# A change to a kernel

A Trainium2 kernel in raw Bass. Each change is traced through the code before it is run; then its result is given, and at the end why.

## The inputs

The reference program's inputs, by name, type and shape:

~~~text
x: float32 [32, 64, 256]
ctx_512: float32 [32, 1601, 128]
L0_xattn_Wq: float32 [256, 256]
L0_xattn_bq: float32 [256]
L0_xattn_Wk: float32 [128, 256]
L0_xattn_bk: float32 [256]
L0_xattn_Wv: float32 [128, 256]
L0_xattn_bv: float32 [256]
L0_xattn_Wo: float32 [256, 256]
L0_xattn_bo: float32 [256]
L0_attn_w_qkv: float32 [256, 768]
L0_ffn_gate_w: float32 [8, 256]
L0_ffn_rms_w: float32 [256]
L0_ffn_W1: float32 [8, 704, 256]
L0_ffn_W2: float32 [8, 704, 256]
L0_ffn_W3: float32 [8, 256, 704]
L1_xattn_Wq: float32 [256, 256]
L1_xattn_Wkv: float32 [512, 128]
L1_xattn_Wo: float32 [256, 256]
L1_attn_W_in: float32 [1024, 256]
L1_attn_W_out: float32 [256, 512]
L1_attn_conv_w_fwd: float32 [512, 4]
L1_attn_conv_b_fwd: float32 [512]
L1_attn_Wx_fwd: float32 [96, 512]
L1_attn_Wdt_fwd: float32 [512, 64]
L1_attn_bdt_fwd: float32 [512]
L1_attn_A_log_fwd: float32 [512, 16]
L1_attn_D_fwd: float32 [512]
L1_attn_conv_w_rev: float32 [512, 4]
L1_attn_conv_b_rev: float32 [512]
L1_attn_Wx_rev: float32 [96, 512]
L1_attn_Wdt_rev: float32 [512, 64]
L1_attn_bdt_rev: float32 [512]
L1_attn_A_log_rev: float32 [512, 16]
L1_attn_D_rev: float32 [512]
L1_ffn_wi_w: float32 [1024, 256]
L1_ffn_wo_w: float32 [256, 1024]
L1_ffn_lora_As: float32 [8, 16, 256]
L1_ffn_lora_Bs: float32 [8, 1024, 16]
L1_ffn_top_k_indices: int32 [2]
L1_ffn_top_k_values: float32 [2]
~~~

## The kernel

This version passes the check below. Parts that the changes do not touch are left out, as marked.

~~~python
import concourse.bass as bass
from concourse import mybir
from concourse.alu_op_type import AluOpType as ALU
from contextlib import ExitStack
F32 = mybir.dt.float32
F32R = mybir.dt.float32r
U32 = mybir.dt.uint32
I32 = mybir.dt.int32
ACT = mybir.ActivationFunctionType
AX = mybir.AxisListType
ds = bass.ds
P = 128
B, LQ, D = 32, 64, 256
LKV, DC = 1601, 128
H, DH = 16, 16
TOK = B * LQ
NT = TOK // P
KD = D // P
NB = 512
NBLK = TOK // NB
TPB = NB // P
# ... lines 22 to 25 left out
NE, DE = 8, 704
# ... lines 27 to 33 left out
DI, NS, KC, R = 512, 16, 4, 64
CI = DI // P
# ... lines 36 to 39 left out
    def sb(name, shape, dt=F32):
        return ctx.enter_context(nc.sbuf_tensor(name, shape, dt))
    def ps(name, shape, dt=F32):
        return ctx.enter_context(nc.psum_tensor(name, shape, dt))
    def sem(name):
        s = ctx.enter_context(nc.semaphore(name))
        sem.taken.append(s)
        return s
    sem.taken = []
# ... lines 49 to 61 left out
def layer_norm(nc, tag, x_sb, xnT, ident, rms=None, rows=None, loads=None):
    UT = 4
    with ExitStack() as ctx:
        sb, ps, sem = alloc(nc, ctx)
# ... lines 66 to 178 left out
    sb, ps, sem = alloc(nc, ctx)
# ... lines 180 to 199 left out
        for n, (c, blk) in enumerate(parts):
# ... lines 201 to 209 left out
        for n, (c, blk) in enumerate(parts):
# ... lines 211 to 213 left out
def cross_attention(nc, tag, x_sb, ident, x_sel, pair_mask, ctxT, wq, wk, wv, wo, bq, bv, bo):
# ... lines 215 to 254 left out
    ORDER = PROLOGUE + [op for s in range(STEPS) for op in step_ops(s)] + [("P", STEPS - 1), ("S", B - 1), ("W", B // 2 - 1)]
    AT = {op: n for n, op in enumerate(ORDER)}
    READS = {"act": 0, "dve": 0}
    READ = []
# ... lines 259 to 262 left out
    with ExitStack() as ctx:
        sb, ps, sem = alloc(nc, ctx)
# ... lines 265 to 334 left out
        bias = sb(f"{tag}_bias", [P, D])
# ... lines 336 to 338 left out
        const_done = sem(f"{tag}_const_done")
# ... lines 340 to 343 left out
        act_free = sem(f"{tag}_act_free")
        dve_free = sem(f"{tag}_dve_free")
        max_done = sem(f"{tag}_max_done")
        score_ready = [sem(f"{tag}_score_ready{ph}") for ph in range(2)]
        exp_done = sem(f"{tag}_exp_done")
# ... lines 349 to 352 left out
        def bank(op):
            return misc_ps[:, AT[op] % NMB, :]
        def last_maximum(b, n):
            return max((("M", b, n, j) for j in range(QUADS)), key=lambda op: AT[op])
        def made(e, op):
            e.wait_ge(misc_ready, AT[op] + 1)
        def read_out(e, op):
            reader, n = READ[AT[op]]
            e.wait_ge(act_free if reader == "act" else dve_free, n)
# ... lines 362 to 369 left out
        def _(pe):
            def open_bank(op):
                if AT[op] >= NMB:
                    read_out(pe, ORDER[AT[op] - NMB])
                return bank(op)
# ... lines 375 to 418 left out
            def spread_sums(op):
                b = op[1]
                dst = open_bank(op)
# ... lines 422 to 424 left out
            def project_out(op):
                dst = open_bank(op)
# ... lines 427 to 431 left out
            def weigh(op):
                s = op[1]
                g = s % NG
                dst = open_bank(op)
# ... lines 436 to 438 left out
                for h, i in enumerate(mine):
                    for r in range(GROUPS):
                        c, half = r // 2, r % 2
# ... lines 442 to 448 left out
            def scores(s):
# ... lines 450 to 463 left out
                def score(n, strips):
                    h, c = parts[n]
                    for j in strips:
                        rows = slice(j * 32, (j + 1) * 32)
# ... lines 468 to 526 left out
        def _(act):
# ... lines 528 to 536 left out
            def keep_values(op):
                g = op[1] % NG
                rows, n = slice(0, keys(tiles(g)[0])), len(tiles(g))
# ... lines 540 to 550 left out
            for s in range(STEPS):
                u, g = divmod(s, NG)
                rows, n = slice(0, keys(tiles(g)[0])), len(tiles(g)) * 2 * P
# ... lines 554 to 606 left out
        def _(dve):
# ... lines 608 to 626 left out
            HALF = GROUPS * LQ // 2
            def invert(op, half):
                read_out(dve, op)
                of = slice(half * HALF, (half + 1) * HALF)
# ... lines 631 to 639 left out
            def gather(op):
                b, g = divmod(op[1], NG)
                total = u_sb[:, b % 2, :, :].rearrange("p r q -> p (r q)")
                made(dve, op)
                if g == 0:
                    nc.vector.tensor_copy(total, bank(op)[:, 0:GROUPS * LQ]).then_inc(dve_free, 1)
                else:
                    read_out(dve, ("P", op[1] - 1))
                    nc.vector.tensor_tensor(total, bank(op)[:, 0:GROUPS * LQ], total, ALU.add).then_inc(dve_free, 1)
# ... lines 649 to 686 left out
def self_attention(nc, x_sb, ident, a):
    QUADS = 4
    HEAD_PAIRS = D // (2 * DH)
    HALF = HEAD_PAIRS // 2
    VB = 3
    with ExitStack() as ctx:
        sb, ps, sem = alloc(nc, ctx)
# ... lines 694 to 733 left out
        x_done = sem("s_x_done")
        block = open_block(nc, ctx, sem)
        FOLDS = 3
        def tokens(t):
            return slice(t * P, (t + 1) * P)
# ... lines 739 to 745 left out
        def _(pool):
            def add_up(t):
                pool.wait_ge(probs_done, t + 1)
                if t > 0:
                    pool.wait_ge(sums_done, t)
                w = probs[:, t % 2, :, :, :].rearrange("p n s k -> p (n s) k")
                nc.gpsimd.tensor_tensor(folded[:, :, 0:32], w[:, :, 0:32], w[:, :, 32:64], ALU.add).then_inc(fold_done, 1)
                pool.wait_ge(fold_done, FOLDS * t + 1)
                nc.gpsimd.tensor_tensor(folded[:, :, 0:16], folded[:, :, 0:16], folded[:, :, 16:32], ALU.add
                                        ).then_inc(fold_done, 1)
                pool.wait_ge(fold_done, FOLDS * t + 2)
                nc.gpsimd.tensor_tensor(folded[:, :, 0:8], folded[:, :, 0:8], folded[:, :, 8:16], ALU.add
                                        ).then_inc(fold_done, 1)
# ... lines 759 to 770 left out
        def _(pe):
            def project(t):
                if t > 0:
                    pe.wait_ge(kept, t)
                for c in range(2 * KD):
                    for k in range(KD):
                        ins = nc.tensor.matmul(qk_ps[:, c, :], w_sb[:, k, c * P:(c + 1) * P], xnT[:, k, tokens(t)],
                                               start=k == 0, stop=k == KD - 1)
                ins.then_inc(qk_done, 1)
                if t > 0:
                    pe.wait_ge(v_done, t)
                for k in range(KD):
                    ins = nc.tensor.matmul(value_ps[:, 0:D], xnT[:, k, tokens(t)], w_sb[:, k, 2 * D:3 * D],
                                           start=k == 0, stop=k == KD - 1)
                ins.then_inc(value_done, 1)
            def scores(t):
# ... lines 787 to 789 left out
                for c in range(KD):
                    for s in range(2):
                        for j in range(QUADS):
                            rows = slice(j * 32, (j + 1) * 32)
# ... lines 794 to 798 left out
            def turn(t):
                pe.wait_ge(probs_done, t + 1)
                for half in range(2):
                    if t + half > 0:
                        pe.wait_ge(pT_done, 2 * t + half)
                    for i in range(HALF):
                        ins = nc.tensor.transpose(
                            pT_ps[:, i, :], probs[:, t % 2, half * HALF + i, :, :].rearrange("p s k -> p (s k)"),
                            ident[:, :])
                    ins.then_inc(trans_done, 1)
# ... lines 809 to 834 left out
        def _(act):
            def keep(t):
# ... lines 837 to 839 left out
                for h in range(2):
                    nc.scalar.activation(qz[:, t % 2, :, h, :],
                                         qk_ps[:, 0:KD, :].rearrange("p c (s q) -> p (c s) q", q=LQ), ACT.Copy,
                                         scale=mask[:, h:h + 1])
# ... lines 844 to 876 left out
        def _(dve):
# ... lines 878 to 889 left out
            def divide(t):
# ... lines 891 to 901 left out
                for s in range(2):
                    for h in range(2):
                        own = rows_of(h)
# ... lines 905 to 918 left out
        sb, ps, sem = alloc(nc, ctx)
# ... lines 920 to 940 left out
        sb, ps, inner_sem = alloc(nc, ctx)
# ... lines 942 to 969 left out
def route(nc, ctx, x_sb, ident, a, w1, w2, w3, rms_w, prob, slot, block_expert, slot_rows,
          rms_in, w_in, zeroed, zero_out, scattered):
    sb, ps, sem = alloc(nc, ctx)
    xnT = normed(nc, ctx, "m")
    rows = sb("m_rows", [P, NT, D])
# ... lines 975 to 1006 left out
    first = sb("m_first", [P, NT, NE])
# ... lines 1008 to 1014 left out
    before = sb("m_before", [P, NE, NT])
# ... lines 1016 to 1119 left out
def expert_blocks(nc, ctx, ident, w1, w2, w3, rms_w, block_expert, slot_rows, slot_out, w_in, scattered, stored):
    sb, ps, sem = alloc(nc, ctx)
    HN = DE // 2
    rows = sb("m_block_rows", [P, 2, D])
    yT = sb("m_yT", [P, 2, KD, P])
    gate = sb("m_gate", [P, 2, HN])
# ... lines 1126 to 1134 left out
    rows_turned = sem("m_rows_turned")
# ... lines 1136 to 1142 left out
    out_done = sem("m_out_done")
# ... lines 1144 to 1147 left out
    def steps(engine, step):
# ... lines 1149 to 1158 left out
    def _(sp):
# ... lines 1160 to 1162 left out
        def step(pair, j, b):
            n = pair * 2 + j
            if exists(b, 2):
                sp.wait_ge(rows_turned, n + 1)
                load(pair * 2 + 2, j)
            sp.wait_ge(out_done, n + 1)
            sp.dma_start(slot_out.rearrange("(b p) d -> b p d", p=P)[ds(n, 1), :, :].rearrange("b p d -> p (b d)"),
                         out[:, j, :]).then_inc(stored[j], 16)
# ... lines 1171 to 1174 left out
    def _(pe):
        def turn_rows(pair, j):
            n = pair * 2 + j
            pe.wait_ge(rows_in[j], pair * 16 + 16)
            pe.wait_ge(yT_done, n)
            for c in range(KD):
                ins = nc.tensor.transpose(yT_ps[:, c * P:(c + 1) * P], rows[:, j, c * P:(c + 1) * P], ident[:, :])
            ins.then_inc(rows_turned, 1)
# ... lines 1183 to 1195 left out
        def step(pair, j, b):
            n = pair * 2 + j
            pe.wait_ge(h_done, n + 1)
            pe.wait_ge(hT_done, n * 2)
            for c in range(EC):
                m = ELAST if c == EC - 1 else P
                ins = nc.tensor.transpose(hT_ps[0:m, c // CB, c % CB * P:(c % CB + 1) * P],
                                          h[:, :, :].rearrange("p a n -> p (a n)")[:, c * P:c * P + m], ident[:, :])
                if c in (CB - 1, EC - 1):
                    ins.then_inc(h_turned, 1)
            if exists(b, 1):
                products(pair + (1 if j else 0), 1 - j)
            if exists(b, 2):
                turn_rows(pair + 1, j)
            e = pe.value_load(block_expert[0:1, ds(n, 1)], min_val=0, max_val=NE - 1)
            pe.wait_ge(hT_done, n * 2 + 2)
            pe.wait_ge(out_done, n)
            for c in range(EC):
                m = ELAST if c == EC - 1 else P
                ins = nc.tensor.matmul(out_ps[:, 0:D], hT[0:m, c, :],
                                       w3[0:m, ds(e, 1), c, :].rearrange("p e n -> p (e n)"),
                                       start=c == 0, stop=c == EC - 1)
            ins.then_inc(out_made, 1)
# ... lines 1219 to 1224 left out
    def _(act):
        def take_rows(n, j):
            act.wait_ge(rows_turned, n + 1)
# ... lines 1228 to 1230 left out
        def silu(n):
            act.wait_ge(up_done, n + 1)
            act.wait_ge(h_done, n)
            nc.scalar.activation(gate[:, :, :], up_ps[:, :, 0:HN], ACT.Silu).then_inc(gate_done, 1)
        def step(pair, j, b):
            n = pair * 2 + j
            act.wait_ge(h_turned, n * 2 + 1)
            act.wait_ge(out_made, n)
            nc.scalar.activation(hT[:, 0:CB, :].rearrange("p c n -> p (c n)"), hT_ps[:, 0, :], ACT.Copy
                                 ).then_inc(hT_done, 1)
            if exists(b, 1):
                silu(n + 1)
            if exists(b, 2):
                take_rows(n + 2, j)
# ... lines 1245 to 1247 left out
        steps(act, step)
    @block.vector
    def _(dve):
        def hidden(n):
            dve.wait_ge(gate_done, n + 1)
            dve.wait_ge(h_turned, n * 2)
            nc.vector.tensor_tensor(h[:, :, :], mul_ps[:, :, 0:HN], gate[:, :, :], ALU.mult).then_inc(h_done, 1)
        def step(pair, j, b):
            n = pair * 2 + j
            dve.wait_ge(h_turned, n * 2 + 2)
            dve.wait_ge(out_made, n)
            nc.vector.tensor_copy(hT[:, CB, :], hT_ps[:, 1, 0:P])
            nc.vector.tensor_copy(hT[0:ELAST, CB + 1, :], hT_ps[0:ELAST, 1, P:2 * P]).then_inc(hT_done, 1)
            if exists(b, 1):
                hidden(n + 1)
            dve.wait_ge(out_made, n + 1)
            if b is None or b > 1:
                dve.wait_ge(stored[j], pair * 16)
            nc.vector.tensor_copy(out[:, j, :], out_ps[:, 0:D]).then_inc(out_done, 1)
        hidden(0)
        steps(dve, step)
def mamba(nc, x_sb, ident, a):
    with ExitStack() as ctx:
        sb, _, outer_sem = alloc(nc, ctx)
# ... lines 1272 to 1289 stand in the diff
    with ExitStack() as ctx:
# ... lines 1291 to 1296 stand in the diff
            sp.dma_start(win[:, :, :], a["b_win"]).then_inc(w_in, 16)
            sp.dma_start(wout[:, :, :], a["b_wout"]).then_inc(dir_in, 16)
            for d, tag in enumerate("fr"):
                sp.dma_start(wx[:, d, :, :], a[f"b{tag}_wx"]).then_inc(dir_in, 16)
                sp.dma_start(wdt[:, d, :], a[f"b{tag}_wdt"]).then_inc(dir_in, 16)
                sp.dma_start(vecs[:, d, :, :], a[f"b{tag}_vecs"]).then_inc(dir_in, 16)
                sp.dma_start(a_log[:, d, :, :], a[f"b{tag}_a_log"]).then_inc(dir_in, 16)
        layer_norm(nc, "ln_b", x_sb, xnT, ident, loads=loads)
        x_ps = ps("b_x_ps", [P, 2, NB])
        z_ps = ps("b_z_ps", [P, 2, NB])
        dbl_ps = ps("b_dbl_ps", [ROWS, 2, NB])
        zeroed = sem("b_zeroed")
        x_done = sem("b_x_done")
# ... lines 1310 to 1319 left out
        def _(sp):
            with sp.Fori(0, NBLK) as blk:
                for d in range(2):
                    tokens = ds(blk * NB, NB)
                    sp.wait_ge(rows_done, blk * 2 + d + 3)
                    sp.dma_start(b_rows[d, :, tokens], xdbl[R:R + NS, d, tokens]).then_inc(rows_out, 16)
            sp.wait_ge(rows_out, NBLK * 2 * 16)
        @block.tensor
        def _(pe):
            pe.wait_ge(w_in, 16)
            pe.wait_ge(dir_in, 16 * DIR_LOADS)
# ... lines 1331 to 1356 left out
        def _(act):
            act.wait_ge(zeroed, 1)
            def silu(blk, c):
                for d in range(2):
                    act.wait_ge(conv_step, blk * (CI * 2 * KC) + (c * 2 * KC + 2 * (KC - 1) + d + 1))
                    t = xc[:, d, c, ds(blk * NB, NB)]
                    nc.scalar.activation(t, t, ACT.Silu).then_inc(xc_done, 1)
            def take_rows(blk):
                for d in range(2):
                    act.wait_ge(dbl_done, blk * 2 + d + 1)
                    nc.scalar.activation(xdbl[:, d, ds(blk * NB, NB)], dbl_ps[:, d, :], ACT.Copy).then_inc(rows_done, 1)
            def input_block(blk, first=False):
                for c in range(CI):
                    act.wait_ge(x_done, blk * CI + (c + 1))
                    if not first or c > 1:
                        act.wait_ge(conv_step, blk * (CI * 2 * KC) + (c - 1) * 2 * KC)
# ... lines 1373 to 1375 left out
                    nc.scalar.activation(zs[:, c, ds(blk * NB, NB)], z_ps[:, c % 2, :], ACT.Silu).then_inc(z_moved, 1)
                    if c > 0:
                        silu(blk, c - 1)
                    elif not first:
                        silu(blk - 1, CI - 1)
                    if c == CI - 1 and not first:
                        take_rows(blk - 1)
            input_block(0, first=True)
            with act.Fori(1, NBLK) as blk:
                input_block(blk)
            silu(NBLK - 1, CI - 1)
            take_rows(NBLK - 1)
        @block.vector
        def _(dve):
            nc.vector.memset(xpad[:, :, :, 0:KC - 1], 0.0)
            nc.vector.memset(xpad[:, :, :, KC - 1 + LQ:], 0.0).then_inc(zeroed, 1)
            def convolve(blk, c):
                dve.wait_ge(x_moved, blk * CI + (c + 3))
                for tap in range(KC):
                    for d in range(2):
                        out = by_sequence(xc[:, d, c, ds(blk * NB, NB)])
                        off = KC - 1 - tap + KC - 1 if d else tap
                        window = xpad[:, c % 2, :, off:off + LQ]
                        if tap == 0:
                            ins = nc.vector.tensor_scalar(out, window, vecs[:, d, c, 0:1], vecs[:, d, c, KC:KC + 1],
                                                          ALU.mult, ALU.add)
                        else:
                            dve.wait_ge(conv_step, blk * (CI * 2 * KC) + (c * 2 * KC + 2 * (tap - 1) + d + 1))
                            ins = nc.vector.scalar_tensor_tensor(out, window, vecs[:, d, c, tap:tap + 1], out,
                                                                 ALU.mult, ALU.add)
                        ins.then_inc(conv_step, 1)
            dve.wait_ge(dir_in, 16 * DIR_LOADS)
            for c in range(CI):
                convolve(0, c)
            with dve.Fori(1, NBLK) as blk:
                for c in range(CI):
                    convolve(blk, c)
# ... lines 1413 to 1431 stand in the diff
    decay_ps = ps("b_decay_ps", [P, 2, NB])
    a_done = sem("b_a_done")
# ... lines 1434 to 1458 stand in the diff
        return p // NBLK, p % NBLK
    def inside(p):
# ... lines 1461 to 1615 stand in the diff
            for c in range(CI):
                ins = nc.vector.tensor_scalar(diag[:, d, c, :], ident[:, :], vecs[:, d, c, KC + 2:KC + 3], None, ALU.mult)
# ... lines 1618 to 1686 stand in the diff
        sb, ps, sem = alloc(nc, ctx)
        xnT = normed(nc, ctx, "f")
        wi = sb("f_wi", [P, KD, FF])
        wo = sb("f_wo", [P, CF, D])
        wk = sb("f_wk", [P, TOPK, KD, FF])
        lora_a = sb("f_lora_a", [RANK, TOPK, D])
        lora_b = sb("f_lora_b", [RANK, TOPK, FF])
        index = sb("f_index", [1, TOPK], I32)
        value = sb("f_value", [P, TOPK])
        i_in = sem("f_i_in")
        w_in = sem("f_w_in")
        lora_in = sem("f_lora_in")
        def loads(sp):
            sp.dma_start(index[:, :], a["f_index"]).then_inc(i_in, 16)
# ... lines 1701 to 1704 left out
            for k in range(TOPK):
                e = sp.value_load(index[0:1, k:k + 1], min_val=0, max_val=NE - 1)
# ... lines 1707 to 1710 left out
        layer_norm(nc, "ln_f", x_sb, xnT, ident, loads=loads)
# ... lines 1712 to 1724 left out
        out_ps = ps("f_out_ps", [P, TPB, NB])
# ... lines 1726 to 1740 left out
        x_done = sem("f_x_done")
# ... lines 1742 to 1744 left out
        def part(blk):
            return slice(blk * NB, (blk + 1) * NB)
        @block.tensor
        def _(pe):
# ... lines 1749 to 1757 left out
            with pe.Fori(0, NBLK) as blk:
# ... lines 1759 to 1770 left out
                pe.wait_ge(x_done, blk * TPB + TPB)
                for c in range(CF):
                    pe.wait_ge(h_lo_done, blk * CF + c + 3)
                    for i in range(TPB):
                        rows = slice(i * P, (i + 1) * P)
# ... lines 1776 to 1780 left out
        def _(act):
            def split_x(blk):
                nc.scalar.activation(x_hi[:, :, part(blk)], xnT[:, :, part(blk)], ACT.Copy).then_inc(x_hi_done, 1)
            split_x(0)
            for n, (k, c, cols) in enumerate(LORA):
                act.wait_ge(wk_done, n + 1)
                nc.scalar.activation(wk_hi[:, k, c, cols], wk[:, k, c, cols], ACT.Copy).then_inc(wk_hi_done, 1)
            act.wait_ge(w_in, 48)
            nc.scalar.activation(wo_hi[:, :, :], wo[:, :, :], ACT.Copy).then_inc(wo_hi_done, 1)
            for blk in range(1, NBLK):
                split_x(blk)
            def split_h(blk, c):
                act.wait_ge(h_done, blk * CF + c + 3)
                act.wait_ge(h_used, blk * CF + c + 1)
                nc.scalar.activation(h_hi[:, c, :], h[:, c % 2, :], ACT.Copy).then_inc(h_hi_done, 1)
# ... lines 1796 to 1804 left out
        def _(dve):
            def split_x(blk):
                dve.wait_ge(x_hi_done, blk + 1)
                nc.vector.tensor_tensor(x_lo[:, :, part(blk)], xnT[:, :, part(blk)], x_hi[:, :, part(blk)].bitcast(F32),
                                        ALU.subtract).then_inc(x_lo_done, 1)
# ... lines 1810 to 1832 left out
            with dve.Fori(0, NBLK) as blk:
# ... lines 1834 to 1847 left out
                for i in range(TPB):
                    x_t = x_sb[:, ds(blk * TPB + i, 1), :].rearrange("p a d -> p (a d)")
                    nc.vector.tensor_tensor(x_t, out_ps[:, i, 0:D], x_t, ALU.add).then_inc(x_done, 1)
def program(nc, a, out):
    with ExitStack() as ctx:
        sb, ps, sem = alloc(nc, ctx)
        x_sb = sb("x", [P, NT, D])
        ident = sb("ident", [P, P])
# ... lines 1856 to 1947 left out
~~~

## The check

Each version is built for the chip and then run in the instruction-level simulator with its race detector on. The run must end, and the outputs must be finite and agree with the reference within bounds. A version can fail by a data race, a semaphore race, a deadlock, NaN or inf, wrong values, a read of memory that it has not written, or a refusal by the build. The simulator fills memory that was never written with NaN and refuses most reads of bytes that still belong to an earlier tile. The race detector takes semaphore waits and drains, with what follows from them, as order. Queue order serves between TensorE's matmuls and transposes, except in the row-tile case below; on another engine it does not order a compute instruction's write after an earlier compute instruction's read, whatever the distance. It also counts as data races, when nothing orders them, two engines on one PSUM bank and 32-partition quadrant, reads included; two matmuls from different row tiles of one tiling mode into one bank and quadrant; and two Pool instructions in which different Q7 cores both read or both write the same 16 partitions, the cores being counted from each operand's start partition. A wait on an engine's compute instruction covers its earlier compute instructions. Most reads of SBUF or PSUM bytes last written under another tensor's name are refused, padding included.

## Change 1, to the kernel above

~~~diff
--- before.py
+++ after.py
@@ -1272,18 +1272,17 @@
         zs = sb("b_zs", [P, CI, TOK])
         xc = sb("b_xc", [P, 2, CI, TOK])
         xdbl = sb("b_xdbl", [R + 2 * NS, 2, TOK])
-        wx = sb("b_wx", [P, 2, CI, R + 2 * NS])
         wdt = sb("b_wdt", [R, 2, DI])
         wout = sb("b_wout", [P, CI, D])
         vecs = sb("b_vecs", [P, 2, CI, KC + 3])
         a_log = sb("b_a_log", [P, 2, CI, NS])
         b_rows = nc.dram_tensor("b_b_rows", (2, NS, TOK), F32, kind="Internal").ap()
         dir_in = outer_sem("b_dir_in")
-        project(nc, x_sb, ident, a, zs, xc, xdbl, wx, wdt, wout, vecs, a_log, b_rows, dir_in)
+        project(nc, x_sb, ident, a, zs, xc, xdbl, wdt, wout, vecs, a_log, b_rows, dir_in)
         recur(nc, ctx, outer_sem, x_sb, ident, zs, xc, xdbl, wdt, wout, vecs, a_log, b_rows)
 def by_sequence(ap):
     return ap.rearrange("p (s l) -> p s l", l=LQ)
-def project(nc, x_sb, ident, a, zs, xc, xdbl, wx, wdt, wout, vecs, a_log, b_rows, dir_in):
+def project(nc, x_sb, ident, a, zs, xc, xdbl, wdt, wout, vecs, a_log, b_rows, dir_in):
     SEQ = NB // LQ
     DIR_LOADS = 9
     ROWS = R + 2 * NS
@@ -1291,6 +1290,7 @@
         sb, ps, sem = alloc(nc, ctx)
         xnT = normed(nc, ctx, "b")
         win = sb("b_win", [P, KD, 2 * DI])
+        wx = sb("b_wx", [P, 2, CI, R + 2 * NS])
         xpad = sb("b_xpad", [P, 2, SEQ, PADL])
         w_in = sem("b_win_in")
         def loads(sp):
@@ -1413,19 +1413,22 @@
 def recur(nc, ctx, outer_sem, x_sb, ident, zs, xc, xdbl, wdt, wout, vecs, a_log, b_rows):
     sb, ps, sem = alloc(nc, ctx)
     PASSES = 2 * NBLK
-    TPH = TPB // 2
-    BY_ACT = TPB - 1
-    PARTS = NS * BY_ACT + 1
-    a_neg = sb("b_a_neg", [P, 2, CI, NS])
+    STATES = PASSES * NS
+    FIRST = 2
+    CAP = 80.0
+    TURNED = (1, 0, 3, 2)
+    READ = (0, 3, 2)
+    SUMMED = 1
+    OH = D // 2
+    a_neg = a_log
     diag = sb("b_diag", [P, 2, CI, P])
-    table = sb("b_table", [P, 1])
-    dt = sb("b_dt", [P, CI, NB])
+    dt = sb("b_dt", [P, 2, CI, NB])
     dtx = sb("b_dtx", [P, CI, NB])
     b_all = sb("b_b_all", [P, 2, NB])
     c_turned = sb("b_c_turned", [P, 2, NT, NS])
-    drive = sb("b_drive", [P, 2, CI, NB])
+    drive = sb("b_drive", [P, 3, 2, NB])
     state = sb("b_state", [P, 2, CI, NB])
-    read = sb("b_read", [P, BY_ACT, DI])
+    read = sb("b_read", [P, len(READ), DI])
     total = sb("b_total", [P, DI])
     acc_ps = ps("b_acc_ps", [P, CI, NB])
     turn_ps = ps("b_turn_ps", [P, 2, NB])
@@ -1434,25 +1437,22 @@
     const_done = sem("b_const_done")
     b_in = [sem(f"b_b_in{j}") for j in range(2)]
     step_done = sem("b_step_done")
-    abs_done = sem("b_abs_done")
+    raw_done = sem("b_raw_done")
+    cap_done = sem("b_cap_done")
+    excess_done = sem("b_excess_done")
     exp_done = sem("b_exp_done")
-    soft_done = sem("b_soft_done")
-    relu_done = sem("b_relu_done")
+    log_done = sem("b_log_done")
     dt_done = sem("b_dt_done")
     dtx_done = sem("b_dtx_done")
-    rows_turned = sem("b_rows_turned")
-    c_done = sem("b_c_done")
     edge_done = sem("b_edge_done")
     decay_done = sem("b_decay_done")
     drive_done = sem("b_drive_done")
     state_done = sem("b_state_done")
     turn_done = sem("b_turn_done")
-    read_done = sem("b_read_done")
-    total_done = sem("b_total_done")
+    act_free = sem("b_act_free")
+    dve_free = sem("b_dve_free")
     acc_done = sem("b_acc_done")
     y_done = sem("b_y_done")
-    out_done = sem("b_out_done")
-    x_done = sem("b_x_done")
     sem.taken.extend(outer_sem.taken)
     block = open_block(nc, ctx, sem)
     def direction(p):
@@ -1461,155 +1461,269 @@
         return slice(0, LQ - 1) if direction(p)[0] else slice(1, LQ)
     def tokens(p):
         return slice(direction(p)[1] * NB, (direction(p)[1] + 1) * NB)
-    def c_of(p, n, i):
+    def scratch(q):
+        return state[:, q, :, :] if q < FIRST else xc[:, 0, :, 0:NB]
+    def extra(k):
+        p, n = divmod(k, NS)
+        if n == 0 or n >= NS - 3:
+            return ("skip", 0 if n == 0 else n - (NS - 4))
+        if p == 0:
+            return None
+        steps, outs = ((1, 2, 11, 12), 3) if p == 1 else ((1, 2, 3, 4), 5)
+        if n in steps:
+            return ("step", p + 1, steps.index(n)) if p + 1 < PASSES else None
+        if outs <= n < outs + 2 * TPB:
+            return ("out", p - 1) + divmod(n - outs, 2)
+        return None
+    def softplus_at(p):
+        return ((13, 14), (13, 14), (14, 14, 14, 14), 14, (15, 15)) if p == 1 else ((5, 6), (7, 8), (8, 9, 10, 11), 12, (14, 14))
+    USES = [("rows", d) for d in range(2)]
+    for k in range(STATES):
+        USES += [("tile", k, i) for i in TURNED]
+        if extra(k) is not None and extra(k)[0] != "skip":
+            USES.append(extra(k))
+    USES += [("out", PASSES - 1, i, h) for i in range(TPB) for h in range(2)]
+    AT = {use: n for n, use in enumerate(USES)}
+    READS = {"act": 0, "dve": 0}
+    READ_AT = {}
+    for use in USES:
+        by = "dve" if use[0] == "out" or use[0] == "tile" and use[2] == SUMMED else "act"
+        READS[by] += 1
+        READ_AT[use] = (by, READS[by])
+    SUMS = []
+    for k in range(STATES):
+        if k > 0:
+            SUMS.append(("read", k - 1, 2))
+        if k > 0 and k % NS == 0:
+            SUMS.append(("total", k // NS - 1))
+        SUMS += [("read", k, 0), ("read", k, 1)]
+    SUMS += [("read", STATES - 1, 2), ("total", PASSES - 1)]
+    SUM_AT = {s: n + 1 for n, s in enumerate(SUMS)}
+    def bank(use):
+        return turn_ps[:, AT[use] % 2, :]
+    def made(e, use):
+        e.wait_ge(turn_done, AT[use] + 1)
+    def read_out(e, use):
+        by, n = READ_AT[use]
+        e.wait_ge(act_free if by == "act" else dve_free, n)
+    def c_of(k, i):
+        p, n = divmod(k, NS)
         d, blk = direction(p)
         return c_turned[:, d, blk * TPB + i, n:n + 1]
-    STATES = [(p, n) for p in range(PASSES) for n in range(NS)]
     @block.sync
     def _(sp):
-        for k, (p, n) in enumerate(STATES):
+        for k in range(STATES):
+            p, n = divmod(k, NS)
             if k >= 2:
-                sp.wait_ge(drive_done, (k - 1) * CI)
+                sp.wait_ge(drive_done, (k - 1) * 2)
             sp.dma_start(b_all[:, k % 2, :], b_rows[direction(p)[0], n:n + 1, tokens(p)].rearrange("n t -> (n t)")
                          .partition_broadcast(P)).then_inc(b_in[k % 2], 16)
     @block.tensor
     def _(pe):
-        pe.wait_ge(const_done, 1)
+        def open_bank(use):
+            if AT[use] >= 2:
+                read_out(pe, USES[AT[use] - 2])
+            return bank(use)
+        def step(q, c, dst):
+            d = direction(q)[0]
+            return nc.tensor.matmul(dst, wdt[:, d, c * P:(c + 1) * P], xdbl[0:R, d, tokens(q)], start=True, stop=True)
         def turn_rows():
             own = slice(R, R + 2 * NS)
             for d in range(2):
+                dst = open_bank(("rows", d))
                 for t in range(NT):
-                    ins = nc.tensor.transpose(turn_ps[:, d, t * 2 * NS:(t + 1) * 2 * NS], xdbl[own, d, t * P:(t + 1) * P],
+                    ins = nc.tensor.transpose(dst[:, t * 2 * NS:(t + 1) * 2 * NS], xdbl[own, d, t * P:(t + 1) * P],
                                               ident[own, own])
-            ins.then_inc(rows_turned, 1)
+                ins.then_inc(turn_done, 1)
         def turn(k, i):
-            if i == 0:
-                pe.wait_ge(state_done, (k + 1) * CI)
-            if i >= 2:
-                pe.wait_ge(read_done, k * BY_ACT + i - 1)
-            elif k > 0 and i == 0:
-                pe.wait_ge(read_done, k * BY_ACT)
-            elif k > 0:
-                pe.wait_ge(total_done, k)
+            dst = open_bank(("tile", k, i))
             for c in range(CI):
-                ins = nc.tensor.transpose(turn_ps[:, i % 2, c * P:(c + 1) * P], state[:, k % 2, c, i * P:(i + 1) * P],
-                                          ident[:, :])
+                ins = nc.tensor.transpose(dst[:, c * P:(c + 1) * P], state[:, k % 2, c, i * P:(i + 1) * P], ident[:, :])
             ins.then_inc(turn_done, 1)
-        def add_up(i, part):
+        def add_up(i, part, first=False):
             for c in range(CI):
                 ins = nc.tensor.matmul(acc_ps[:, c, i * P:(i + 1) * P], part[:, c * P:(c + 1) * P], ident[:, :],
-                                       start=False, stop=True, skip_group_check=True)
+                                       start=first, stop=True, skip_group_check=True)
             ins.then_inc(acc_done, 1)
-        def gather(k, i):
-            pe.wait_ge(read_done, k * BY_ACT + i + 1)
-            add_up(i, read[:, i, :])
-        def output(p):
+        def gather(k, r):
+            p, n = divmod(k, NS)
+            if n == 0 and r == 0:
+                if p > 0:
+                    pe.wait_ge(y_done, p * CI)
+                else:
+                    pe.wait_ge(raw_done, FIRST * CI)
+            read_out(pe, ("tile", k, READ[r]))
+            add_up(READ[r], read[:, r, :], first=n == 0 and r == 0)
+        def add_total(p):
+            read_out(pe, ("tile", (p + 1) * NS - 1, SUMMED))
+            add_up(SUMMED, total)
+        def output(use):
+            _, p, i, h = use
             d, blk = direction(p)
-            for i in range(TPB):
-                for c in range(CI):
-                    t = blk * TPB + i
-                    ins = nc.tensor.matmul(turn_ps[:, i // TPH, i % TPH * D:(i % TPH + 1) * D],
-                                           xc[:, d, c, t * P:(t + 1) * P], wout[:, c, :], start=c == 0, stop=c == CI - 1)
-                if i % TPH == TPH - 1:
-                    ins.then_inc(out_done, 1)
-        for p in range(PASSES):
-            d, blk = direction(p)
+            t = blk * TPB + i
+            dst = open_bank(use)
+            pe.wait_ge(y_done, (p + 1) * CI)
             for c in range(CI):
-                if p > 0:
-                    pe.wait_ge(y_done, (p - 1) * CI + c + 1)
-                nc.tensor.matmul(acc_ps[:, c, :], wdt[:, d, c * P:(c + 1) * P], xdbl[0:R, d, tokens(p)],
-                                 start=True, stop=True).then_inc(step_done, 1)
-            if p > 0:
-                output(p - 1)
+                ins = nc.tensor.matmul(dst[:, 0:OH], xc[:, d, c, t * P:(t + 1) * P], wout[:, c, h * OH:(h + 1) * OH],
+                                       start=c == 0, stop=c == CI - 1)
+            ins.then_inc(turn_done, 1)
+        def besides(k):
+            use = extra(k)
+            p = k // NS
+            if use is None:
+                return
+            if use[0] == "skip":
+                c = use[1]
+                nc.tensor.matmul(acc_ps[:, c, :], diag[:, direction(p)[0], c, :], xc[:, direction(p)[0], c, tokens(p)],
+                                 start=False, stop=True, skip_group_check=True)
+            elif use[0] == "step":
+                step(use[1], use[2], open_bank(use)).then_inc(turn_done, 1)
             else:
-                turn_rows()
+                output(use)
+        pe.wait_ge(const_done, 1)
+        for q in range(FIRST):
             for c in range(CI):
-                pe.wait_ge(relu_done, p * CI + c + 1)
-                nc.tensor.matmul(acc_ps[:, c, :], diag[:, d, c, :], xc[:, d, c, tokens(p)], start=True, stop=True)
-            if p > 0:
-                pe.wait_ge(x_done, p * 2)
-            else:
-                pe.wait_ge(c_done, 1)
-            for n in range(NS):
-                k = p * NS + n
-                turn(k, 0)
-                turn(k, 1)
-                if n > 0:
-                    gather(k - 1, 2)
-                turn(k, 2)
-                gather(k, 0)
-                turn(k, 3)
-                gather(k, 1)
-            gather((p + 1) * NS - 1, 2)
-            pe.wait_ge(total_done, (p + 1) * NS)
-            add_up(BY_ACT, total)
-        pe.wait_ge(y_done, PASSES * CI)
-        output(PASSES - 1)
+                if q > 0:
+                    pe.wait_ge(raw_done, c + 1)
+                step(q, c, acc_ps[:, c, :]).then_inc(step_done, 1)
+        turn_rows()
+        for k in range(STATES):
+            pe.wait_ge(state_done, (k + 1) * CI)
+            turn(k, 1)
+            turn(k, 0)
+            if k > 0:
+                gather(k - 1, 2)
+            if k > 0 and k % NS == 0:
+                add_total(k // NS - 1)
+            turn(k, 3)
+            turn(k, 2)
+            gather(k, 0)
+            besides(k)
+            gather(k, 1)
+        gather(STATES - 1, 2)
+        add_total(PASSES - 1)
+        for i in range(TPB):
+            for h in range(2):
+                output(("out", PASSES - 1, i, h))
     @block.scalar
     def _(act):
-        def make_decay(p, n, c):
-            q = (p * NS + n) * CI + c
+        def make_decay(k, c):
+            p, n = divmod(k, NS)
+            q = k * CI + c
             if n == 0:
                 act.wait_ge(dt_done, p * CI + c + 1)
+            if n == 0 and direction(p)[1] == 0 and c < 2:
+                act.wait_ge(edge_done, direction(p)[0] * 2 + c + 1)
             if q >= 2:
                 act.wait_ge(state_done, q - 1)
             nc.scalar.activation(by_sequence(decay_ps[:, c % 2, :])[:, :, inside(p)],
-                                 by_sequence(dt[:, c, :])[:, :, inside(p)], ACT.Exp,
+                                 by_sequence(dt[:, p % 2, c, :])[:, :, inside(p)], ACT.Exp,
                                  scale=a_neg[:, direction(p)[0], c, n:n + 1]).then_inc(decay_done, 1)
-        def read_tile(p, n, i):
-            k = p * NS + n
-            act.wait_ge(turn_done, k * TPB + i + 1)
+        def read_tile(k, r):
+            use = ("tile", k, READ[r])
+            made(act, use)
             if k > 0:
-                act.wait_ge(acc_done, p * PARTS + (n - 1) * BY_ACT + i + 1 if n > 0 else p * PARTS)
-            nc.scalar.activation(read[:, i, :], turn_ps[:, i % 2, :], ACT.Copy, scale=c_of(p, n, i)).then_inc(read_done, 1)
-        nc.scalar.activation(a_neg[:, :, :, :], a_log[:, :, :, :], ACT.Exp).then_inc(a_done, 1)
-        for p in range(PASSES):
-            d, blk = direction(p)
-            if p > 0:
-                act.wait_ge(drive_done, p * NS * CI)
-            bias = vecs[:, d, :, KC + 1:KC + 2]
+                act.wait_ge(acc_done, SUM_AT["read", k - 1, r])
+            nc.scalar.activation(read[:, r, :], bank(use), ACT.Copy, scale=c_of(k, READ[r])).then_inc(act_free, 1)
+        def keep_step(q, c, src):
+            return nc.scalar.activation(dt[:, q % 2, c, :], src, ACT.Identity, bias=vecs[:, direction(q)[0], c, KC + 1:KC + 2])
+        def exponential(q, c):
+            act.wait_ge(excess_done, q * CI + c + 1)
+            nc.scalar.activation(scratch(q)[:, c, :], scratch(q)[:, c, :], ACT.Exp).then_inc(exp_done, 1)
+        def logarithm(q, c):
+            act.wait_ge(exp_done, q * CI + c + 1)
+            nc.scalar.activation(scratch(q)[:, c, :], scratch(q)[:, c, :], ACT.Ln, bias=1.0).then_inc(log_done, 1)
+        def besides(k):
+            use = extra(k - 1) if k > 0 else None
+            if use is not None and use[0] == "step":
+                made(act, use)
+                keep_step(use[1], use[2], bank(use)).then_inc(act_free, 1)
+            p, n = divmod(k, NS)
+            if p > 0 and p + 1 < PASSES:
+                _, _, exps, logs, _ = softplus_at(p)
+                for c in range(CI):
+                    if exps[c] == n:
+                        exponential(p + 1, c)
+                if logs == n:
+                    for c in range(CI):
+                        logarithm(p + 1, c)
+        nc.scalar.activation(a_neg[:, :, :, :], a_neg[:, :, :, :], ACT.Exp).then_inc(a_done, 1)
+        for q in range(FIRST):
             for c in range(CI):
-                act.wait_ge(step_done, p * CI + c + 1)
-                nc.scalar.activation(dtx[:, c, :], acc_ps[:, c, :], ACT.Abs, bias=bias[:, c, :]).then_inc(abs_done, 1)
+                act.wait_ge(step_done, q * CI + c + 1)
+                keep_step(q, c, acc_ps[:, c, :]).then_inc(raw_done, 1)
+        for q in range(FIRST):
             for c in range(CI):
-                act.wait_ge(abs_done, p * CI + c + 1)
-                nc.scalar.activation(dtx[:, c, :], dtx[:, c, :], ACT.Exp, scale=-1.0).then_inc(exp_done, 1)
+                exponential(q, c)
+        for d in range(2):
+            made(act, ("rows", d))
+            nc.scalar.activation(c_turned[:, d, :, :], bank(("rows", d)).rearrange("p (t r) -> p t r", r=2 * NS)[:, :, NS:],
+                                 ACT.Copy).then_inc(act_free, 1)
+        for q in range(FIRST):
             for c in range(CI):
-                act.wait_ge(exp_done, p * CI + c + 1)
-                nc.scalar.activation(dtx[:, c, :], dtx[:, c, :], ACT.Ln, bias=1.0).then_inc(soft_done, 1)
-            if p == 0:
-                act.wait_ge(a_done, 2)
-            nc.scalar.activation(table[:, :], a_neg[:, 0, 0, 0:1], ACT.Exp)
-            act.wait_ge(edge_done, d + 1)
-            if p == 0:
-                act.wait_ge(rows_turned, 1)
-                nc.scalar.activation(c_turned[:, :, :, :],
-                                     turn_ps[:, :, :].rearrange("p d (t r) -> p d t r", r=2 * NS)[:, :, :, NS:], ACT.Copy
-                                     ).then_inc(c_done, 1)
-                act.wait_ge(c_done, 1)
-            for n in range(NS):
-                k = p * NS + n
-                for c in range(CI):
-                    make_decay(p, n, c)
-                    if n > 0 and c > 0:
-                        read_tile(p, n - 1, c - 1)
-            for i in range(BY_ACT):
-                read_tile(p, NS - 1, i)
+                logarithm(q, c)
+        act.wait_ge(a_done, 2)
+        act.wait_ge(act_free, 2)
+        for c in range(2):
+            make_decay(0, c)
+        for k in range(STATES):
+            if k > 0:
+                read_tile(k - 1, 0)
+            make_decay(k, 2)
+            if k > 0:
+                read_tile(k - 1, 1)
+            make_decay(k, 3)
+            if k > 0:
+                read_tile(k - 1, 2)
+            if k + 1 < STATES:
+                make_decay(k + 1, 0)
+            besides(k)
+            if k + 1 < STATES:
+                make_decay(k + 1, 1)
+        for r in range(len(READ)):
+            read_tile(STATES - 1, r)
     @block.gpsimd
     def _(pool):
-        def make_drive(k, c):
-            if k > 1:
-                pool.wait_ge(state_done, (k - 2) * CI + c + 2)
-            nc.gpsimd.tensor_tensor(drive[:, k % 2, c:c + 2, :], b_all[:, k % 2:k % 2 + 1, :].broadcast_to([P, 2, NB]),
-                                    dtx[:, c:c + 2, :], ALU.mult).then_inc(drive_done, 2)
-        for p in range(PASSES):
-            for n in range(NS):
-                k = p * NS + n
-                pool.wait_ge(b_in[k % 2], k // 2 * 16 + 16)
-                if n == 0:
-                    pool.wait_ge(dtx_done, p * CI + CI)
-                for c in range(0, CI, 2):
-                    make_drive(k, c)
+        def make_drive(k, half):
+            p, n = divmod(k, NS)
+            h = 2 * k + half
+            if n == 0:
+                pool.wait_ge(dtx_done, p * CI + half * 2 + 2)
+            if h >= 3:
+                pool.wait_ge(state_done, (h - 2) * 2)
+            nc.gpsimd.tensor_tensor(drive[:, h % 3, :, :], b_all[:, k % 2:k % 2 + 1, :].broadcast_to([P, 2, NB]),
+                                    dtx[:, half * 2:half * 2 + 2, :], ALU.mult).then_inc(drive_done, 1)
+        def cap(q, half):
+            read_out(pool, ("step", q, half * 2 + 1))
+            if q == FIRST:
+                pool.wait_ge(turn_done, AT["out", 0, TPB - 1, 1] + 1)
+            of = slice(half * 2, half * 2 + 2)
+            nc.gpsimd.tensor_scalar(scratch(q)[:, of, :], dt[:, q % 2, of, :], CAP, None, ALU.min).then_inc(cap_done, 2)
+        def excess(q, half):
+            pool.wait_ge(cap_done, q * CI + half * 2 + 2)
+            of = slice(half * 2, half * 2 + 2)
+            nc.gpsimd.tensor_tensor(dt[:, q % 2, of, :], dt[:, q % 2, of, :], scratch(q)[:, of, :], ALU.subtract
+                                    ).then_inc(excess_done, 2)
+        def join(q, half):
+            pool.wait_ge(excess_done, q * CI + half * 2 + 2)
+            pool.wait_ge(log_done, q * CI + half * 2 + 2)
+            of = slice(half * 2, half * 2 + 2)
+            nc.gpsimd.tensor_tensor(dt[:, q % 2, of, :], dt[:, q % 2, of, :], scratch(q)[:, of, :], ALU.add
+                                    ).then_inc(dt_done, 2)
+        for k in range(STATES):
+            p, n = divmod(k, NS)
+            pool.wait_ge(b_in[k % 2], k // 2 * 16 + 16)
+            for half in range(2):
+                make_drive(k, half)
+            if p > 0 and p + 1 < PASSES:
+                caps, excesses, _, _, joins = softplus_at(p)
+                for half in range(2):
+                    if caps[half] == n:
+                        cap(p + 1, half)
+                    if excesses[half] == n:
+                        excess(p + 1, half)
+                    if joins[half] == n:
+                        join(p + 1, half)
     @block.vector
     def _(dve):
         for d in range(2):
@@ -1618,69 +1732,93 @@
         ins.then_inc(const_done, 1)
         dve.wait_ge(a_done, 1)
         nc.vector.tensor_scalar(a_neg[:, :, :, :], a_neg[:, :, :, :], -1.0, None, ALU.mult).then_inc(a_done, 1)
-        def scan(p, n, c):
-            k = p * NS + n
-            dve.wait_ge(drive_done, k * CI + c // 2 * 2 + 2)
+        def clear_edge(d, j):
+            edge = slice(LQ - 1, LQ) if d else slice(0, 1)
+            if d:
+                dve.wait_ge(state_done, (NBLK * NS - 1) * CI + 3 + j)
+            nc.vector.memset(by_sequence(decay_ps[:, j, :])[:, :, edge], 0.0).then_inc(edge_done, 1)
+        def scan(k, c):
+            p = k // NS
+            h = 2 * k + c // 2
+            dve.wait_ge(drive_done, h + 1)
             dve.wait_ge(decay_done, k * CI + c + 1)
             if k > 1:
-                dve.wait_ge(turn_done, (k - 1) * TPB)
+                dve.wait_ge(turn_done, AT["tile", k - 2, TURNED[-1]] + 1)
             def order(ap):
                 return ap[:, ::-1] if direction(p)[0] else ap
-            nc.vector.tensor_tensor_scan(order(state[:, k % 2, c, :]), order(decay_ps[:, c % 2, :]), order(drive[:, k % 2, c, :]),
-                                         0.0, ALU.mult, ALU.add).then_inc(state_done, 1)
-        def sum_tile(p, n):
-            k = p * NS + n
-            tile = turn_ps[:, BY_ACT % 2, :]
+            nc.vector.tensor_tensor_scan(order(state[:, k % 2, c, :]), order(decay_ps[:, c % 2, :]),
+                                         order(drive[:, h % 3, c % 2, :]), 0.0, ALU.mult, ALU.add).then_inc(state_done, 1)
+        def sum_tile(k):
+            p, n = divmod(k, NS)
+            use = ("tile", k, SUMMED)
             if k == 0:
-                dve.wait_ge(c_done, 1)
-            dve.wait_ge(turn_done, (k + 1) * TPB)
+                dve.wait_ge(act_free, 2)
+            made(dve, use)
             if n == 0:
                 if p > 0:
-                    dve.wait_ge(acc_done, p * PARTS)
-                ins = nc.vector.tensor_scalar(total[:, :], tile, c_of(p, n, BY_ACT), None, ALU.mult)
+                    dve.wait_ge(acc_done, SUM_AT["total", p - 1])
+                ins = nc.vector.tensor_scalar(total[:, :], bank(use), c_of(k, SUMMED), None, ALU.mult)
             else:
-                dve.wait_ge(total_done, k)
-                ins = nc.vector.scalar_tensor_tensor(total[:, :], tile, c_of(p, n, BY_ACT), total[:, :], ALU.mult, ALU.add)
-            ins.then_inc(total_done, 1)
-        def add_output(p):
-            for i in range(2):
-                dve.wait_ge(out_done, p * 2 + i + 1)
-                t = direction(p)[1] * TPB + i * TPH
-                x_t = x_sb[:, t:t + TPH, :].rearrange("p a d -> p (a d)")
-                nc.vector.tensor_tensor(x_t, turn_ps[:, i, 0:TPH * D], x_t, ALU.add).then_inc(x_done, 1)
-        for p in range(PASSES):
-            d, blk = direction(p)
-            if blk == 0:
-                edge = slice(LQ - 1, LQ) if d else slice(0, 1)
-                for j in range(2):
-                    ins = nc.vector.memset(by_sequence(decay_ps[:, j, :])[:, :, edge], 0.0)
-                ins.then_inc(edge_done, 1)
-            for c in range(CI):
-                dve.wait_ge(abs_done, p * CI + c + 1)
-                nc.vector.tensor_scalar(dt[:, c, :], acc_ps[:, c, :], vecs[:, d, c, KC + 1:KC + 2], 0.0,
-                                        ALU.add, ALU.max).then_inc(relu_done, 1)
-            for c in range(CI + 1):
-                if c < CI:
-                    dve.wait_ge(relu_done, p * CI + c + 1)
-                    dve.wait_ge(soft_done, p * CI + c + 1)
-                    nc.vector.tensor_tensor(dt[:, c, :], dt[:, c, :], dtx[:, c, :], ALU.add).then_inc(dt_done, 1)
-                if c > 0:
-                    dve.wait_ge(dt_done, p * CI + c)
-                    nc.vector.tensor_tensor(dtx[:, c - 1, :], dt[:, c - 1, :], xc[:, d, c - 1, tokens(p)], ALU.mult
-                                            ).then_inc(dtx_done, 1)
-            if p > 0:
-                add_output(p - 1)
-            for n in range(NS):
-                for c in range(CI):
-                    if c == CI - 1 and n > 0:
-                        sum_tile(p, n - 1)
-                    scan(p, n, c)
-            sum_tile(p, NS - 1)
-            dve.wait_ge(acc_done, (p + 1) * PARTS)
+                read_out(dve, ("tile", k - 1, SUMMED))
+                ins = nc.vector.scalar_tensor_tensor(total[:, :], bank(use), c_of(k, SUMMED), total[:, :], ALU.mult, ALU.add)
+            ins.then_inc(dve_free, 1)
+        def gate(p):
+            d = direction(p)[0]
+            dve.wait_ge(acc_done, SUM_AT["total", p])
             for c in range(CI):
                 nc.vector.tensor_tensor(xc[:, d, c, tokens(p)], acc_ps[:, c, :], zs[:, c, tokens(p)], ALU.mult
                                         ).then_inc(y_done, 1)
-        add_output(PASSES - 1)
+        def make_dtx(q):
+            for c in range(CI):
+                dve.wait_ge(dt_done, q * CI + c + 1)
+                if q > 0:
+                    dve.wait_ge(drive_done, 2 * (q * NS - 1) + c // 2 + 1)
+                nc.vector.tensor_tensor(dtx[:, c, :], dt[:, q % 2, c, :], xc[:, direction(q)[0], c, tokens(q)], ALU.mult
+                                        ).then_inc(dtx_done, 1)
+        def add_output(use):
+            _, p, i, h = use
+            made(dve, use)
+            x_t = x_sb[:, direction(p)[1] * TPB + i, h * OH:(h + 1) * OH]
+            nc.vector.tensor_tensor(x_t, bank(use)[:, 0:OH], x_t, ALU.add).then_inc(dve_free, 1)
+        for j in range(2):
+            clear_edge(0, j)
+        for q in range(FIRST):
+            for c in range(CI):
+                dve.wait_ge(raw_done, q * CI + c + 1)
+                nc.vector.tensor_scalar(scratch(q)[:, c, :], dt[:, q % 2, c, :], CAP, None, ALU.min).then_inc(cap_done, 1)
+                dve.wait_ge(cap_done, q * CI + c + 1)
+                nc.vector.tensor_tensor(dt[:, q % 2, c, :], dt[:, q % 2, c, :], scratch(q)[:, c, :], ALU.subtract
+                                        ).then_inc(excess_done, 1)
+        for q in range(FIRST):
+            for c in range(CI):
+                dve.wait_ge(log_done, q * CI + c + 1)
+                nc.vector.tensor_tensor(dt[:, q % 2, c, :], dt[:, q % 2, c, :], scratch(q)[:, c, :], ALU.add
+                                        ).then_inc(dt_done, 1)
+            if q == 0:
+                make_dtx(0)
+        for k in range(STATES):
+            p, n = divmod(k, NS)
+            scan(k, 0)
+            if k > 0:
+                sum_tile(k - 1)
+            scan(k, 1)
+            if n == 1 and p > 0:
+                gate(p - 1)
+            if n == NS - 1 and p + 1 < PASSES:
+                make_dtx(p + 1)
+            scan(k, 2)
+            if k + 1 == NBLK * NS:
+                clear_edge(1, 0)
+            scan(k, 3)
+            if k + 1 == NBLK * NS:
+                clear_edge(1, 1)
+            if k > 0 and extra(k - 1) is not None and extra(k - 1)[0] == "out":
+                add_output(extra(k - 1))
+        sum_tile(STATES - 1)
+        gate(PASSES - 1)
+        for i in range(TPB):
+            for h in range(2):
+                add_output(("out", PASSES - 1, i, h))
 def feed_forward(nc, x_sb, ident, a):
     TOPK = 2
     with ExitStack() as ctx:
~~~

### Trace

**Step 1. Hunks in order.**
- `wx` moves from the outer scope into `project`.
- The `recur` header: `a_neg` aliases `a_log`; `dt` gets two slots; `drive` becomes a ring of three half-states; `table` goes. `state[:, q]` or `xc[:, 0, :, 0:NB]` serves as scratch.
- Semaphores: `raw_done`, `cap_done`, `excess_done`, `log_done`, `act_free` and `dve_free` replace others.
- `extra`, `softplus_at`, `USES` and `SUMS` schedule the two `turn_ps` banks and the `acc_ps` adds.
- PE: the first gather opens `acc_ps` with `start`; the skip matmul and next steps move inside the state loop.
- ACT, Pool and DVE: softplus becomes min/exp/ln/add, from pass 2 on partly on Pool; outputs come in halves of 128 columns.

**Step 2. Space.** Outer bytes: zs 32768, xc 65536, xdbl 16384, wdt 4096, wout 4096, vecs 224, a_log 512 = 123616. Inner: diag 4096, dt 16384, dtx 8192, b_all 4096, c_turned 2048, drive 12288, state 16384, read 6144, total 2048 = 71680. With `x` 16384 and `ident` 512 the sum is 212192, against about 208 KiB. The passing version was +3072 (wx) +512 (a_neg) +32 (table) −4096 = 480 bytes less. About 600 bytes remain for any program-level tensor in the omitted lines; a small residual risk. PSUM is 4+2+2 = 8 banks. `wx` is loaded and read only in `project`, under its own name.

**Step 3. Bank order.** `USES` is rows 0, rows 1, then per state tiles 1,0,3,2 and at most one extra (a step or an out), and at the end the last pass's eight outs. PE issues `turn(k,1)`, `turn(k,0)`, `turn(k,3)`, `turn(k,2)`, `besides(k)`: the same. ACT reads 0,3,2, then the step of `extra(k-1)`; DVE reads tile 1, then the out. Both match their counters. `rows` leaves `act_free` at 2, which ACT and DVE await before using `c_turned`. Each bank reopens only after `read_out` of the use two before, so neither a PSUM conflict nor a row-tile conflict with the K=64 step matmuls arises.

**Step 4. Do the accumulators start cleanly?** `gather(k,0)` at n=0 writes columns 0:128 of every c with `start=True`. The Trainium skill's PSUM page says this clears the written bits of the whole bank, so later adds overwrite the other columns first. Skip c=0 follows at n=0, and c=1,2,3 at n=13,14,15. Columns of tile 1 are overwritten by the skip and `add_total` adds to them. `y_done >= p*CI` (or `raw_done >= 8`) precedes the restart. `SUMS` lists read(k-1,2), total, read(k,0), read(k,1), exactly the PE order.

**Step 5. Can the pass edge deadlock?** At k=16 PE needs `y_done >= 4` in `gather(16,0)`. DVE gates at k=17 after `scan(17,1)`. That scan needs decay(17,1), waiting `state_done >= 68`, the end of state 16. `gate(0)` needs total(0), which PE adds before `turn(16,3)`. `turn(16,3)` needs `sum_tile(16)`, placed after `scan(17,0)`; `turn(16,2)` needs ACT's `read_tile(16,0)`, at the head of ACT trip 17. None depends on `gather(16,0)`. No cycle.

**Step 6. Drive ring.** h=3 waits `state_done >= 2`, the two scans of h=0; h=255 waits 506, the scans through h=252. DVE waits `drive_done >= h+1`. The b DMA for k=2 waits 2 and for k=127 waits 252, the halves of state k-2 and before.

**Step 7. First softplus.** Scratch 0 and 1 is `state`. Does `scan(0,c)` overwrite it behind DVE's own read? Decay(0,c) waits `dt_done >= c+1`, and the scan waits for decay, so an ordered chain exists. For state 1, decay(1,0) waits `state_done >= 3`, later in DVE's queue than all initial adds. The in-place DVE pairs wait `cap_done`; ACT's exp and ln wait `excess_done` and `exp_done`.

**Step 8. Softplus q=2 on Pool.** Steps are made at n=1,2,11,12 of pass 1 and kept by ACT one state later. Slot 0 of `dt` was last read by decay(15,3); DVE scan(15,3) follows it and ACT waits that `state_done` before trip 18. `cap(2,0)` at n=13 waits out(0,3,1), made at n=10, so y of block 0 has been consumed before `xc[:,0,:,0:NB]` is overwritten. Half 1 at n=14 waits ACT `besides(29)`, which needs `state_done >= 119`; Pool already issued h=59. Counts: DVE leaves `cap_done` 8, Pool makes 10 and 12, and waits 10 and 12. ACT's four exps in `besides(30)` need `excess_done` up to 12, from Pool trip 30; its logs follow. Joins in Pool trip 31 come after h=62 and 63, so `make_dtx(2)` between `scan(31,1)` and `scan(31,2)` finds `drive_done` 63 and 64 reachable. No cycle closes here either.

**Step 9. Later passes.** For q=3: steps n=1..4, caps 5,6, excess 7,8, exps 8..11, logs 12, joins 14. Could `cap(3)` overwrite scratch while Pool's `join(2)` reads it? Join raises `dt_done`, DVE's `make_dtx(2)` waits 12, and Pool waits `dtx_done` 12 at k=32: ordered. Engine-mixed counters (`cap_done`, `excess_done`, `dt_done`) have all DVE increments ahead of Pool's, by `dtx_done`. Pass 7 yields no step.

**Step 10. Edges.** `clear_edge(1,0)` waits 63·4+3 = 255, the reader of bank 0; `(1,1)` waits 256. ACT waits `edge_done` 3 and 4 before decay(64,0) and (64,1). DVE's later read of its memset is ordered through `decay_done`.

**Step 11. Buffers `read`, `total`, `dtx`, `xc`, `x_sb`.** `read` r waits the add of read(k-1,r). `total` at n=0 waits SUM total(p-1), otherwise its own `dve_free`. `gate` writes xc after the skips, which acc_done covers. `x_sb` in pass 4 revisits block 0, ordered behind pass 0 by `dve_free` into PE and `turn_done` back. In the tail eight outs alternate banks after `y_done` 32.

**Step 12. Values and legality.** ln(1 + exp(min(x,80))) + excess reproduces softplus; exp(80) ≈ 5.5e34 is finite in fp32. Pool touches only SBUF, always from partition 0. `a_neg` in place: exp, then `a_done` 1, negate, `a_done` 2 before ACT reads.

**Step 13. Weighing.** No fault was found. The riskiest access is Pool's cap writing `xc[:, 0, :, 0:NB]`, closed by `pool.wait_ge(turn_done, AT["out", 0, TPB - 1, 1] + 1)`. The remaining doubt is the margin of about 600 bytes. The forecast is a pass.

Verdict before the run: it passes the check (chance of passing: 88 in 100).

### Result

The version passed the check. It also gave the right result on a Trainium2 chip.

## Why change 1 passed

A near version failed with a data race:

~~~text
RaceCondition: Single-core race (core 0)
WRITE(b_decay_ps) without proper synchronization with prior op READ(b_decay_ps) which is DVE instruction #3853, but this WRITE is only synchronized with DVE instructions through #3846.
Prior Instruction I-64861 : DVE TensorScalarPtr wait:S[b_turn_done]>=286 out=[dt.float32@b_state_set+3072:[[4096, 128], [1, 512]]] in=[dt.float32@b_decay_ps_set:[[1024, 128], [1, 512]], 0, dt.float32@b_drive_set+1024:[[3072, 128], [1, 512]]] op0=AluOpType.mult reverse0=False op1=AluOpType.add reverse1=False apply_transpose=False is_tensor_scalar_addr=False is_scalar_tensor_tensor=True is_tensor_tensor_scan=True negate_second_output=False  update:S[b_state_done]++1
[cut]
~~~

From that version to this one:

~~~diff
--- before.py
+++ after.py
@@ -1735,4 +1735,6 @@
         def clear_edge(d, j):
             edge = slice(LQ - 1, LQ) if d else slice(0, 1)
+            if d:
+                dve.wait_ge(state_done, (NBLK * NS - 1) * CI + 3 + j)
             nc.vector.memset(by_sequence(decay_ps[:, j, :])[:, :, edge], 0.0).then_inc(edge_done, 1)
         def scan(k, c):
~~~

The place that could most easily have broken is the second edge clear. `clear_edge(1, 0)` stands right after `scan(63, 2)`, and both touch bank 0 of `decay_ps`: the scan reads it, the memset writes it. Both run on the Vector engine, where by the check's stated rule queue order does not order a write after an earlier read.

The line that orders them is `dve.wait_ge(state_done, (NBLK * NS - 1) * CI + 3 + j)`. It gives 63·4 + 3 = 255 for j = 0, the count after `scan(63, 2)`, and 256 for j = 1, the count after `scan(63, 3)`.

The near version differs only by this wait. Its message names a DVE scan as the prior reader. State offset 3072 is slot 1, c = 2; the decay offset is 0, bank 0; drive offset 1024 is slot 1 = 127 % 3. The wait 286 is `AT["tile", 61, 2] + 1`: 2 + 62·4 + 36 extras. All of this fits `scan(63, 2)`. The writer is cut from the message. In both versions ACT's next write of that bank, `make_decay(64, 0)`, waits `state_done >= 255`, so the unordered writer is the memset of `clear_edge(1, 0)`, to which the only differing lines belong.

`clear_edge(0, j)` needs no such wait, because it precedes every scan. The Trainium skill's VectorE page describes a pipeline flush after each op, but adds that a next op that is not held starts earlier, so it does not settle whether the missing wait does harm on a chip; no chip run of the near version is shown.

The trace in hindsight. The forecast was right. Step 10 decided it: "waits 255 = 63·4+3, the reader of bank 0" in substance, and 256 for bank 1, both recounted as correct. Step 13 called Pool's cap on `xc` the riskiest access, while the near version's run shows the edge clear to be a real weak place; step 10 had closed it with the right wait. Step 2 rested on left-out lines for any further program-level tensor: its 212192 bytes recount correctly, and the passing build settles that the space suffices. The result also bears out the absence of a cycle in steps 5 and 8 and the bank order in step 3. The chip run adds that the result was right there too.

To carry over. When a memset on the Vector engine is placed among scans that read the bytes it writes, check that a wait that covers the last of those scans, or an explicit drain, stands before it, since this checker does not take queue order for a write after a read there.
